# A change to a kernel

A Trainium2 kernel in raw Bass. Each change is traced through the code before it is run; then its result is given, and at the end why.

## The inputs

The reference program's inputs, by name, type and shape:

~~~text
x: float32 [64, 128, 128]
ctx_768: float32 [64, 77, 96]
L0_xattn_w_q: float32 [128, 1024]
L0_xattn_w_kv: float32 [96, 2048]
L0_xattn_w_out: float32 [1024, 128]
L0_xattn_b_out: float32 [128]
L0_ffn_router_w: float32 [8, 128]
L0_ffn_w1: float32 [8, 176, 128]
L0_ffn_w2: float32 [8, 128, 176]
L0_ffn_w3: float32 [8, 176, 128]
L0_ffn_sw1: float32 [176, 128]
L0_ffn_sw2: float32 [128, 176]
L0_ffn_sw3: float32 [176, 128]
~~~

## The kernel

This version passes the check below. Parts that the changes do not touch are left out, as marked.

~~~python
import numpy as np
import concourse.bass as bass
from concourse import mybir
from contextlib import ExitStack
NB, NQ, D = 64, 128, 128
NK, DC = 77, 96
H, DH = 16, 64
E, I = 8, 176
GB = 4
HK = H * NK
KR = 96
IC = I - 128
CG = 64
# ... lines 14 to 20 stand in the diff
TINY = 2.0 ** -60
BIG = 3.0e38
SX = 4096.0
CB = 8
# ... lines 25 to 39 left out
ROUTED = [g // 2 for g in PGRAN]
NR = sum(ROUTED)
NS = NB // GB
# ... lines 43 to 54 stand in the diff
                        mybir.dt.uint32, mybir.dt.int32)
    ACT, ALU, AX = mybir.ActivationFunctionType, mybir.AluOpType, mybir.AxisListType
    ds = bass.ds
    stack = ExitStack()
    with stack:
        def sb(name, shape, dt=F):
            return stack.enter_context(nc.sbuf_tensor(name, shape, dt))
        def bank(name):
            return stack.enter_context(nc.psum_tensor(name, [128, 512], F))
# ... lines 64 to 66 left out
        ys_d = [nc.dram_tensor(f"ys{p}", (PGRAN[p] * GRAN, D), F).ap() for p in range(NP)]
        xp_d = nc.dram_tensor("xp", (NB * NQ, 2 * D), HF).ap()
        X = sb("X", [128, NB, D])
        ctx_raw_t = sb("ctx_raw", [128, NB * NK])
        wv_hi = sb("wv_hi", [DC, H * DH], R)
        wv_lo = sb("wv_lo", [DC, H * DH], R)
        wo_hi = sb("wo_hi", [128, 8, D], HF)
        wo_lo = sb("wo_lo", [128, 8, D], HF)
        cg_hi = sb("cg_hi", [DC, GB * NK], R)
        cg_lo = sb("cg_lo", [DC, GB * NK], R)
        cv_hi = sb("cv_hi", [DC, 2, NK], R)
        cv_lo = sb("cv_lo", [DC, 2, NK], R)
# ... lines 79 to 83 left out
        v_hi = sb("v_hi", [KR, 2, H, DH + 1], HF)
        v_lo = sb("v_lo", [KR, 2, H, DH + 1], HF)
        O = sb("O", [128, 2, H * DH])
        O_hi = sb("O_hi", [128, H * DH], HF)
        O_lo = sb("O_lo", [128, H * DH], HF)
# ... lines 89 to 99 left out
        ident = sb("ident", [128, 128])
        hc = sb("hc", [128, 3, 128], HF)
        kc = sb("kc", [128, NKC])
        rw = sb("rw", [128, E])
# ... lines 104 to 113 stand in the diff
        lgc = sb("lgc", [128, 2, CB, E])
        pk = sb("pk", [128, 2, CB, E])
        rest = sb("rest", [128, CB, E])
# ... lines 117 to 122 left out
        prod = sb("prod", [128, 2, CB, E])
        pos = sb("pos", [128, NCH, 2 * CB], U)
        best = sb("best", [128, NCH, 2 * CB])
        posf = sb("posf", [128, NCH, 2 * CB])
        pos_y = sb("pos_y", [128, NCH, 2 * CB], U)
# ... lines 128 to 130 left out
        with ExitStack() as phase_a:
            def early(name, shape, dt=F):
                return phase_a.enter_context(nc.sbuf_tensor(name, shape, dt))
            a_hi = early("a_hi", [128, H * D], R)
            a_lo = early("a_lo", [128, H * D], R)
            G = early("G", [128, 2 * GB, H, NK])
# ... lines 137 to 147 left out
        siluC = sb("siluC", [128, 2, NT])
        HR = 3
        hA = sb("hA", [128, HR, NT])
# ... lines 151 to 156 stand in the diff
        wq_raw = O[0:DH, :, :].rearrange("p a n -> p (a n)")
        P_flat = P[:, :, :].rearrange("p a n -> p (a n)")
        wv_raw = P_flat[0:DC, 0:H * DH]
        X_flat = X[:, :, :].rearrange("p b n -> p (b n)")
        wk_raw = X_flat[0:DH, XP[2] * D:XP[2] * D + H * DC]
        w2_early = X_flat[:, XP[2] * D:XP[2] * D + 2 * WE]
        W13 = (E + 1) * (128 + CG)
        wo_raw = X_flat[:, XP[3] * D:XP[3] * D + H * DH]
        w1_raw = X_flat[:, XP[3] * D + H * DH:XP[3] * D + H * DH + W13]
        w3_raw = X_flat[:, XP[3] * D + H * DH + W13:XP[3] * D + H * DH + 2 * W13]
        G_flat = G[:, :, :, :].rearrange("p b h k -> p (b h k)")
        hid_h, tri_h, one_h = (hc[:, i, :] for i in range(3))
        SB = [bank(f"S{p}") for p in range(3)]
        QB = [bank(f"Q{p}") for p in range(2)]
# ... lines 171 to 177 stand in the diff
                 "a_G a_Vhi a_exp a_PThi a_Ohi a_xT a_cg a_cv a_x2h p_cv "
                 "d_max d_sub d_Vlo d_rec d_On d_PTlo d_res d_bn d_aggr d_cg d_tab d_step d_gate d_posy "
                 "p_ve p_rstd p_xb p_xln p_x2f p_x2lo p_lg p_M p_pos p_step p_Olo "
# ... lines 181 to 183 left out
        names += [f"sc{r}" for r in range(RING)] + [f"xp{r}" for r in range(4)] + [f"ga{r}" for r in range(YR)]
        s = {n: sem(n) for n in names}
        FIRST, LAST = -GB, NB + 1
# ... lines 187 to 192 left out
        def on(t, lo, hi):
            return lo <= t < hi
        def wait(eng, name, value):
            if value > 0:
                eng.wait_ge(s[name], value)
        def q_bank(j, c):
            return (5 * j + (0, 1, 3, 4)[c]) % 2
        def g_bank(t, k):
            if t < 0 and k == 3:
                return SB[(t - FIRST) % 3]
            return WB[(2, 0, 1, 0)[k]]
# ... lines 204 to 216 left out
        def scattered(eng, b):
            wait(eng, f"sc{b % RING}", 32 * (b // RING + 1))
# ... lines 219 to 232 left out
        def y_bank(m):
            return QB[1] if m > Y_TWO and m % 2 else WB[2]
# ... lines 235 to 247 left out
        for q in range(NS):
            ready = first_of(batch_part(q * GB) + 1) + LAG + 2
            free = max(free, ready) + PACE
# ... lines 251 to 255 left out
        def _(sp):
            for k, (lo, hi) in enumerate(((0, 4), (4, H))):
                sp.dma_start(wk_raw[:, lo * DC:hi * DC], wk_d[:, lo * DC:hi * DC]).then_inc(s[f"ld_qk{k}"], 16)
                sp.dma_start(wq_raw[:, lo * D:hi * D], wq_d[:, lo * D:hi * D]).then_inc(s[f"ld_qk{k}"], 16)
            for k, (lo, hi) in enumerate(CP):
# ... lines 261 to 271 stand in the diff
            sp.dma_start(w1_raw, w1_d).then_inc(s["ld_w1"], 16)
            sp.dma_start(w3_raw, w3_d).then_inc(s["ld_w3"], 16)
            sp.dma_start(kc[:, :], kc_d).then_inc(s["ld_kc"], 16)
            sp.dma_start(hc[:, :, :], hc_d).then_inc(s["ld_hc"], 16)
            def turn_heads(t):
                wait(sp, "s_out", t - 1)
                for name, half_, to, of in (("turn_hi", "a_Ohi", OT_hi, O_hi), ("turn_lo", "p_Olo", OT_lo, O_lo)):
                    sp.wait_ge(s[half_], 2 * t)
                    sp.dma_start(to[:, :, :], of[:, :], transpose=True).then_inc(s[name], 16)
# ... lines 281 to 286 left out
            def clear_edges(t):
                for p in range(NP):
                    i = t - TAB_SLOT[p] - TAB_PIECES + 2
                    if not on(i, 0, EDGE_SLOTS):
# ... lines 291 to 330 left out
            def store_out(i):
                k = ORDER[i]
                wait(sp, "e_X", i + 1)
# ... lines 334 to 345 stand in the diff
                if on(t, 1, NB + 1):
                    turn_heads(t)
                if on(t - 4, 0, NB):
# ... lines 349 to 355 left out
            for n in range(NI + LAG + 2):
                if on(n - LAG - 1, 0, NR):
# ... lines 358 to 362 left out
                if on(LAST + n - 8, LAST - 3, NB):
                    store_rows(LAST + n - 8)
            for i in OUT_ORDER:
                store_out(i)
            sp.wait_ge(s["st_out"], 16 * NS)
# ... lines 368 to 382 stand in the diff
                ins.then_inc(s["p_step"], 1)
                steps.append(1)
                pool.wait_ge(s["p_step"], len(steps))
# ... lines 386 to 390 left out
            def place(c, t):
# ... lines 392 to 394 left out
                step(pool.tensor_tensor(posx[:, :, :], now[:, T_RK:T_ALL].rearrange("p (b e) -> p b e", e=E),
                                        at.unsqueeze(1).broadcast_to([128, CB, E]), ALU.add))
                pool.tensor_tensor(base[:, c + 1, :], now[:, T_ALL:T_END], at, ALU.add).then_inc(s["p_base"], 1)
            def place_picks(c):
                for k in range(2):
                    step(pool.tensor_tensor(prod[:, k, :, :], pk[:, k, :, :], posx[:, :, :], ALU.mult))
                flat = prod[:, :, :, :].rearrange("p k b e -> p (k b) e")
# ... lines 402 to 406 left out
            def index(of, b, k):
                col = k * CB + b % CB
                return bass.IndirectOffsetOnAxis(ap=of[:, b // CB, col:col + 1], axis=0)
            def scatter(b, k):
                pool.indirect_dma_start(out=xs_d[batch_part(b)][:, :], out_offset=index(pos, b, k), in_=x2cat[:, b % RING, :],
                                        in_offset=None).then_inc(s[f"sc{b % RING}"], 16)
# ... lines 413 to 418 left out
            def x2_rows(t):
# ... lines 420 to 426 left out
                pool.tensor_scalar(x2f[:, b % 2, :], X[:, b, :], mv[:, k, 1, 0:1], rstd[:, k, 1:2],
                                   ALU.subtract, ALU.mult).then_inc(s["p_x2f"], 1)
            def x2_low(t):
                b = t - 4
                pool.wait_ge(s["a_x2h"], b + 1)
                pool.tensor_tensor(x2cat[:, b % RING, D:2 * D], x2f[:, b % 2, :], x2cat[:, b % RING, 0:D],
                                   ALU.subtract).then_inc(s["p_x2lo"], 1)
            def spread(t):
                lo, hi = 0 if t + 2 < NB else 1, 2 if t >= 3 else 1
                wait(pool, "d_aggr", t + 3)
                pool.tensor_scalar(ve[:, lo:hi], mv[:, t % 2, lo:hi, 1], EPS, 1.0 / (SX * SX), ALU.add, ALU.mult).then_inc(s["p_ve"], 1)
# ... lines 438 to 445 left out
            def x_loaded(eng, b):
                eng.wait_ge(s[f"ld_x{max(k for k in range(4) if XP[k] <= b)}"], 16)
            def O_low(t):
                for k in range(2):
# ... lines 450 to 452 left out
                    pool.tensor_tensor(O_lo[:, half_], O[:, (t + 1) % 2, half_], O_hi[:, half_], ALU.subtract).then_inc(s["p_Olo"], 1)
            def slot(t):
                if chunk_of(t, S_PLACE) is not None:
                    members(chunk_of(t, S_PLACE))
                if on(t, -1, NB - 1):
# ... lines 458 to 461 left out
                    pool.tensor_scalar(xln[:, (t + 1) % 2, :], X[:, t + 1, :], mv[:, k, 0, 0:1], rstd[:, k, 0:1],
                                       ALU.subtract, ALU.mult).then_inc(s["p_xln"], 1)
                    wait(pool, "a_cv", t + 2)
                    pool.tensor_tensor(cv_lo[:, (t + 1) % 2, :], ctx_raw[:, (t + 1) * NK:(t + 2) * NK],
                                       cv_hi[:, (t + 1) % 2, :].bitcast(F), ALU.subtract).then_inc(s["p_cv"], 1)
                if on(t - 4, 0, NB):
                    x2_rows(t)
                if on(t, 1, NB + 1):
                    if t == 1:
                        pool.wait_ge(s["ld_id"], 48)
                    x_loaded(pool, t - 1)
                    wait(pool, "d_res", t - 2)
                    pool.tensor_tensor(xb[:, (t + 1) % 2, :], X[:, t - 1, :], bo[:, :], ALU.add).then_inc(s["p_xb"], 1)
                if on(t, 1, NB + 1):
                    O_low(t)
                scatters(t)
                if on(t - 4, 0, NB):
                    x2_low(t)
                if on(t, -2, NB + 3):
                    spread(t)
                if on(t - 5, 0, NB):
                    logits_out(t)
                if chunk_of(t, S_PLACE) is not None:
# ... lines 485 to 503 stand in the diff
                        at = slice(0, CG) if w == 1 else slice(CG, 2 * CG)
                        pool.tensor_tensor(w13C["lo"][:, :, at], raw[:, WE:].rearrange("p (e n) -> p e n", n=CG),
                                           w13C["hi"][:, :, at], ALU.subtract).then_inc(s["w13_lo_done"], 1)
            for t in range(FIRST, LAST + 1):
# ... lines 508 to 528 left out
        def _(act):
            def context_high(t):
                act.wait_ge(s["ld_ctx0" if t == FIRST else "ld_ctx1"], 16)
# ... lines 532 to 534 left out
                act.activation(cg_hi[:, :], ctx_raw[:, ds((t + 4) * NK, GB * NK)], ACT.Copy).then_inc(s["a_cg"], 1)
            for q in range(4):
                act.wait_ge(s["a_mm"], q + 1)
                act.activation(a_hi[0:DC, q * 512:(q + 1) * 512], [*SB, QB[0]][q][0:DC, :], ACT.Copy,
# ... lines 539 to 544 stand in the diff
                if lo == 0:
                    wait(act, "s_S", 3 * t)
                if hi >= T_RK:
# ... lines 548 to 550 left out
                act.activation(xTm[:, (t + 1) % 2, lo:hi], x_bank(t)[:, lo:hi], ACT.Copy).then_inc(s["a_xT"], 1)
            def x2_high(t):
# ... lines 553 to 557 left out
                act.activation(x2cat[:, b % RING, 0:D], x2f[:, b % 2, :], ACT.Copy).then_inc(s["a_x2h"], 1)
            def slot(t):
                j = t % GB
                if on(t, -1, NB - 1):
                    wait(act, "s_V", 2 * t)
                    act.activation(cv_hi[:, (j + 1) % 2, :], ctx_raw[:, ds((t + 1) * NK, NK)], ACT.Copy).then_inc(s["a_cv"], 1)
                def v_high(k):
# ... lines 565 to 572 stand in the diff
                    act.activation(P[:, j % 2, lo * NK:hi * NK], P[:, j % 2, lo * NK:hi * NK], ACT.Exp).then_inc(s["a_exp"], 1)
                def g_out(k):
# ... lines 575 to 578 left out
                    act.activation(G[:, half_ * GB:half_ * GB + GB, 4 * j + k, :],
                                   g_bank(t, k)[:, 0:GB * NK].rearrange("p (b n) -> p b n", b=GB),
                                   ACT.Copy).then_inc(s["a_G"], 1)
                def pt_high(c):
# ... lines 583 to 587 left out
                    act.activation(pt_hi[0:NK, j % 2, c * 512:(c + 1) * 512], QB[q_bank(j, c)][0:NK, :],
                                   ACT.Copy).then_inc(s["a_PThi"], 1)
                def O_high(k):
# ... lines 591 to 594 left out
                    act.activation(O_hi[:, half_], O[:, (t + 1) % 2, half_], ACT.Copy).then_inc(s["a_Ohi"], 1)
                now, gon, old = on(t, 0, NB), on(t, FIRST, NB - GB), on(t, 1, NB + 1)
# ... lines 597 to 614 left out
                if on(t - 4, 0, NB):
                    x2_high(t)
                if gon:
                    g_out(3)
                if on(t + 1, FIRST, NB - GB) and j == GB - 1:
# ... lines 620 to 642 stand in the diff
                        act.activation(w13C["hi"][:, :, at], raw[:, WE:].rearrange("p (e n) -> p e n", n=CG),
                                       ACT.Copy).then_inc(s["w13_hi_done"], 1)
                if t == NB - 1:
                    act.wait_ge(s["ld_w2"], 16)
                    wait(act, "s_G", 4 * NB)
                    act.activation(w2[:, :], w2_raw[:, :], ACT.Copy, scale=fs[:, 10:11]).then_inc(s["w2_done"], 1)
            for t in range(FIRST, LAST + 1):
                slot(t)
            def gate_C(n):
                wait(act, "f_C", n + 1)
                wait(act, "e_hC", n - 1)
                act.activation(siluC[0:IC, n % 2, :], WB[1][0:IC, :], ACT.Silu, scale=fs[0:IC, 11:12]).then_inc(s["g_sC"], 1)
            def gate_A(n):
                wait(act, "f_A", n + 1)
                wait(act, "e_hA", n - 1)
                act.activation(siluA[:, n % 2, :], SB[n % 2][:, :], ACT.Silu, scale=fs[:, 11:12]).then_inc(s["g_sA"], 1)
            def result_out(m):
# ... lines 660 to 662 left out
                act.activation(ysb[:, m % 3, :], y_bank(m)[:, :], ACT.Copy).then_inc(s["g_y"], 1)
            for n in range(NI + LAG + 2):
                if on(n - LAG - 1, 0, NR):
# ... lines 666 to 672 left out
        def _(dve):
            def context_low(t):
                wait(dve, "a_cg", (t + 8) // GB)
                dve.tensor_tensor(cg_lo[:, :], ctx_raw[:, ds((t + 4) * NK, GB * NK)], cg_hi[:, :].bitcast(F),
# ... lines 677 to 685 stand in the diff
                                         a_hi[0:DC, q * 512:(q + 1) * 512].bitcast(F), ALU.mult,
                                         ALU.subtract).then_inc(s["a_lo_done"], 1)
                if q == 0:
                    dve.wait_ge(s["amax_zero"], 1)
                    largest_of(0)
                if q == 1:
# ... lines 692 to 748 stand in the diff
                dve.scalar_tensor_tensor(X[:, t - 2, :], WB[2][:, 0:D], so[:, 4:5], xb[:, t % 2, :], ALU.mult,
                                         ALU.add).then_inc(s["d_res"], 1)
            def moments(t):
# ... lines 752 to 754 left out
                if one:
                    dve.wait_ge(s[f"ld_x{max(k for k in range(4) if XP[k] <= t + 2)}"], 16)
                    last = dve.bn_stats(bn[:, 0, :], X[:, t + 2, :])
                if two:
                    wait(dve, "d_res", t - 2)
                    last = dve.bn_stats(bn[:, 1, :], X[:, t - 3, :])
# ... lines 761 to 774 left out
            def best_of(of, c, k):
                top_k = best[:, c, k * CB:(k + 1) * CB]
                step(dve.tensor_reduce(top_k, of, AX.X, ALU.max))
                step(dve.tensor_tensor(eqs[:, :, :], of, top_k.unsqueeze(2).broadcast_to([128, CB, E]), ALU.is_equal))
                step(dve.tensor_tensor(eqs[:, :, :], eqs[:, :, :],
                                       kc[:, K_RANK:K_RANK + CB * E].rearrange("p (b e) -> p b e", e=E), ALU.mult))
# ... lines 781 to 784 left out
            def choose(c, piece):
# ... lines 786 to 797 left out
                if piece == 3:
                    first_of_ties(1).then_inc(s["d_pick"], 1)
                    dve.tensor_scalar(best[:, c, :], best[:, c, :], fs[:, 15:16], None, ALU.mult).then_inc(s["d_gate"], 1)
            def tables(p, piece):
# ... lines 802 to 840 left out
                if piece == 7:
                    step(dve.tensor_tensor(cnt, cum, n, ALU.subtract))
                    step(dve.scalar_tensor_tensor(cnt, cnt, float(GRAN), k[:, K_CAP:K_CAP + E], ALU.mult, ALU.subtract))
                if piece == 8:
                    step(dve.tensor_copy(step_e[:, 0:1], cnt[:, 0:1]))
                    dve.tensor_tensor(step_e[:, 1:E], cnt[:, 1:E], cnt[:, 0:E - 1], ALU.subtract).then_inc(s["d_tab"], 1)
                if piece == 9:
                    dve.wait_ge(s["d_tab"], p + 1)
                    step(dve.tensor_tensor(shift, flat.unsqueeze(2).broadcast_to([128, wide, E]),
                                           k[:, K_CAP:K_CAP + E].unsqueeze(1).broadcast_to([128, wide, E]), ALU.is_ge))
                if piece == 10:
                    step(dve.tensor_tensor(shift, shift, step_e.unsqueeze(1).broadcast_to([128, wide, E]), ALU.mult))
                if piece == 11:
                    step(dve.tensor_reduce(f[:, 0:wide], shift, AX.X, ALU.add))
                    dve.tensor_tensor(pos_y[:, lo:hi, :].rearrange("p c i -> p (c i)"), flat, f[:, 0:wide], ALU.add).then_inc(s["d_posy"], 1)
            def slot(t):
                j = t % GB
                def piece_max(p):
                    lo, hi = SP[p]
                    wait(dve, "s_S", 3 * t + p + 1)
                    dve.tensor_reduce(top[:, j % 2, lo:hi], SB[p][:, 0:(hi - lo) * NK].rearrange("p (h k) -> p h k", k=NK),
                                      AX.X, ALU.max).then_inc(s["d_max"], 1)
                def piece_sub(p):
                    lo, hi = SP[p]
                    wait(dve, "d_max", 3 * t + p + 1)
                    if p == 0:
                        wait(dve, "s_PT", 4 * (t - 1))
                        if t in (0, 1):
                            dve.wait_ge(s["wv_lo_done"], 1)
                    dve.tensor_tensor(P[:, j % 2, lo * NK:hi * NK].rearrange("p (h k) -> p h k", k=NK),
                                      SB[p][:, 0:(hi - lo) * NK].rearrange("p (h k) -> p h k", k=NK),
                                      top[:, j % 2, lo:hi].unsqueeze(2).broadcast_to([128, hi - lo, NK]),
# ... lines 873 to 881 stand in the diff
                def sums(p):
                    lo, hi = OP[p]
                    wait(dve, "s_O", 3 * (t - 1) + p + 1)
                    dve.reciprocal(rec[:, (j + 1) % 2, lo:hi].unsqueeze(2), piece(p)[:, :, DH:DH + 1]).then_inc(s["d_rec"], 1)
                def normed(p):
# ... lines 887 to 889 left out
                    dve.tensor_tensor(O[:, (j + 1) % 2, lo * DH:hi * DH].rearrange("p (h n) -> p h n", n=DH),
                                      piece(p)[:, :, 0:DH],
                                      rec[:, (j + 1) % 2, lo:hi].unsqueeze(2).broadcast_to([128, hi - lo, DH]),
                                      ALU.mult).then_inc(s["d_On"], 1)
                def pt_low(c):
                    wait(dve, "a_PThi", 4 * t + c + 1)
                    dve.tensor_tensor(pt_lo[0:NK, j % 2, c * 512:(c + 1) * 512], QB[q_bank(j, c)][0:NK, :],
# ... lines 897 to 908 stand in the diff
                    sums(0); sums(1); normed(0); sums(2); normed(1); normed(2)
                if on(t, 0, NB):
                    pt_low(0); pt_low(1)
                if on(t, -2, NB + 3):
                    moments(t)
# ... lines 914 to 939 stand in the diff
            for t in range(FIRST, LAST + 1):
                slot(t)
# ... lines 942 to 947 left out
            def hidden_C(n):
# ... lines 949 to 953 left out
                dve.scalar_tensor_tensor(hC[0:IC, n % HR, :], WB[1][CG:CG + IC, :], fs[CG:CG + IC, 12:13], siluC[0:IC, n % 2, :],
                                         ALU.mult, ALU.mult).then_inc(s["e_hC"], 1)
            def hidden_A(n):
# ... lines 957 to 959 left out
                dve.scalar_tensor_tensor(hA[:, n % HR, :], (SB[2], WB[0])[n % 2][:, :], fs[:, 12:13], siluA[:, n % 2, :],
                                         ALU.mult, ALU.mult).then_inc(s["e_hA"], 1)
            def X4(q):
                return X[:, q * GB:(q + 1) * GB, :].rearrange("p b n -> p (b n)")
            def shared_add(i):
# ... lines 965 to 968 left out
                dve.scalar_tensor_tensor(X4(q), y_bank(NR + i)[:, :], fs[:, 14:15], X4(q), ALU.mult, ALU.add).then_inc(s["e_X"], 1)
            def add_gathered(q):
# ... lines 971 to 975 left out
                for k in range(2):
                    col = k * CB + q * GB % CB
                    gate = best[:, q * GB // CB, col:col + GB].unsqueeze(2).broadcast_to([128, GB, D])
                    dve.tensor_tensor(rows[k].rearrange("p (i n) -> p i n", n=D), rows[k].rearrange("p (i n) -> p i n", n=D), gate,
                                      ALU.mult).then_inc(s["e_add"], 1)
# ... lines 981 to 998 left out
        def _(pe):
# ... lines 1000 to 1010 left out
            def project(t):
                if on(t, FIRST, NB - GB):
                    wait(pe, "a_G", 4 * (t + 4) + 1)
                wait(pe, "d_res", t - 2)
                if t == 2:
                    pe.wait_ge(s["wo_lo_done"], 1)
                wait(pe, "turn_hi", 16 * (t - 1))
                wait(pe, "turn_lo", 16 * (t - 1))
                for c in range(8):
                    pe.matmul(WB[2][:, 0:D], OT_hi[:, c, :], wo_hi[:, c, :], start=(c == 0), stop=False)
                    pe.matmul(WB[2][:, 0:D], OT_hi[:, c, :], wo_lo[:, c, :], start=False, stop=False)
                    last = pe.matmul(WB[2][:, 0:D], OT_lo[:, c, :], wo_hi[:, c, :], start=False, stop=(c == 7))
                last.then_inc(s["s_out"], 1)
            def turn(t):
# ... lines 1025 to 1030 left out
                if x:
                    wait(pe, "p_xln", t + 2)
                    if t == -1:
                        pe.wait_ge(s["ld_id"], 48)
                    last = pe.transpose(to[:, 0:NQ], xln[:, (t + 1) % 2, :], ident[:, :])
                if x2:
                    wait(pe, "p_x2f", t - 3)
                    last = pe.transpose(to[:, T_X2:T_LG], x2f[:, t % 2, :], ident[:, :])
# ... lines 1039 to 1041 left out
                if pre:
# ... lines 1043 to 1047 left out
                    pe.matmul(to[:, T_RK:T_ALL], tri_h, flat, start=True, stop=False)
                    for i in range(1, CB):
                        pe.matmul(to[:, T_RK + i * E:T_ALL], one_h, flat[:, 0:(CB - i) * E], start=False, stop=(i == CB - 1))
# ... lines 1051 to 1056 stand in the diff
                    wait(pe, "a_xT", t + 1)
                    wait(pe, "a_G", 4 * (t - j) + 16)
                    half_ = (t // GB) % 2
                    for p, (lo, hi) in enumerate(SP):
                        wait(pe, "d_On", 3 * (t - 2) + p + 1)
                        pe.matmul(SB[p][:, 0:(hi - lo) * NK], xTm[:, j % 2, 0:NQ],
                                  G_flat[:, ds((half_ * GB + j) * HK + lo * NK, (hi - lo) * NK)],
                                  start=True, stop=True).then_inc(s["s_S"], 1)
                def values(k):
                    wait(pe, "p_cv", t + 1)
                    if k == 0:
                        wait(pe, "a_G", 4 * (t + 4) if on(t, FIRST, NB - GB) else 4 * NB)
                        if t >= NB - GB:
                            wait(pe, "d_Vlo", 2 * t)
                    if t == 0:
                        pe.wait_ge(s["wv_lo_done"], 1)
                        pe.wait_ge(s["a_G"], 16)
                    cols = slice(k * 512, (k + 1) * 512)
                    three(WB[k][0:NK, :], cv_hi[:, j % 2, :], cv_lo[:, j % 2, :], wv_hi[:, cols],
                          wv_lo[:, cols]).then_inc(s["s_V"], 1)
                def g_piece(k):
                    if k == 0:
# ... lines 1079 to 1084 stand in the diff
                        if on(t, 0, NB):
                            wait(pe, "d_Vlo", 2 * t + k)
                        else:
                            wait(pe, "a_G", 4 * (t + 3) + k + 1)
                    elif t < 0:
                        pe.wait_ge(s["a_lo_done"], 4)
                        wait(pe, "a_G", 4 * (t + 2))
                    else:
                        wait(pe, "a_G", 4 * (t + 4) + 2)
                    h = 4 * j + k
                    three(g_bank(t, k)[:, 0:GB * NK], a_hi[0:DC, h * D:(h + 1) * D], a_lo[0:DC, h * D:(h + 1) * D],
                          cg_hi[:, :], cg_lo[:, :]).then_inc(s["s_G"], 1)
                def pv(p):
                    lo, hi = OP[p]
                    b = (j + 1) % 2
                    if on(t, 0, NB):
# ... lines 1101 to 1103 left out
                    if p == 0:
                        wait(pe, "d_PTlo", 4 * t)
                        wait(pe, "d_Vlo", 2 * t)
                        if t == 1:
                            pe.wait_ge(s["ones_set"], 2)
                    for i, h in enumerate(range(lo, hi)):
                        out = SB[p][:, i * (DH + 1):(i + 1) * (DH + 1)]
                        ph, pl = (w[0:KR, b, h * NQ:(h + 1) * NQ] for w in (pt_hi, pt_lo))
                        pe.matmul(out, ph, v_hi[:, b, h, :], start=True, stop=False)
                        pe.matmul(out, ph, v_lo[:, b, h, :], start=False, stop=False)
                        last = pe.matmul(out, pl, v_hi[:, b, h, :], start=False, stop=True)
                    last.then_inc(s["s_O"], 1)
                def p_turn(c):
# ... lines 1117 to 1121 left out
                    for i in range(4):
                        h = 4 * c + i
                        last = pe.transpose(QB[q_bank(j, c)][0:NK, i * NQ:(i + 1) * NQ],
                                            P[:, j % 2, h * NK:(h + 1) * NK], ident[:, :])
                    last.then_inc(s["s_PT"], 1)
                now, gon, old = on(t, 0, NB), on(t, FIRST, NB - GB), on(t, 1, NB + 1)
# ... lines 1128 to 1139 left out
                if gon:
                    g_piece(2)
                if on(t, 2, LAST):
# ... lines 1143 to 1150 stand in the diff
                slot(t)
            def rows_turn(n):
                rows_loaded(pe, n)
# ... lines 1154 to 1178 left out
            def up_C(n, pieces_n):
# ... lines 1180 to 1183 left out
                if n == 0:
                    pe.wait_ge(s["d_Vlo"], 2 * NB)
# ... lines 1186 to 1188 left out
                up(WB[1], wC["hi"], wC["lo"], n, pieces_n).then_inc(s["f_C"], 1)
# ... lines 1190 to 1194 left out
            def up_B(n, pieces_n):
                wait(pe, "e_hA", n - 1)
                up((SB[2], WB[0])[n % 2], w13A[3, "hi"], w13A[3, "lo"], n, pieces_n).then_inc(s["f_B"], 1)
# ... lines 1198 to 1233 left out
def kernel(x, ctx_768, L0_xattn_w_q, L0_xattn_w_kv, L0_xattn_w_out, L0_xattn_b_out, L0_ffn_router_w,
# ... lines 1235 to 1244 left out
    third = np.concatenate([w2, sw2[None]]).transpose(0, 2, 1)
# ... lines 1246 to 1281 left out
~~~

## The check

Each version is built for the chip and then run in the instruction-level simulator with its race detector on. The run must end, and the outputs must be finite and agree with the reference within bounds. A version can fail by a data race, a semaphore race, a deadlock, NaN or inf, wrong values, a read of memory that it has not written, or a refusal by the build. The simulator fills memory that was never written with NaN and refuses most reads of bytes that still belong to an earlier tile.

## Change 1, to the kernel above

~~~diff
--- before.py
+++ after.py
@@ -14,7 +14,7 @@
 SP = [(0, 6), (6, 12), (12, 16)]
 CP = [(0, GB), (GB, 34), (34, NB)]
 OP = [(0, 6), (6, 11), (11, 16)]
-XP = [0, 4, 8, 28, NB]
+XP = [0, 4, 11, 29, NB]
 EPS = 1e-5
 VBOOST = 128.0
 WBOOST = 16384.0
@@ -43,12 +43,14 @@
 NI = NR + NS
 WE = (E + 1) * 128
 LAG = 2
+T_AMAX, T_POW = 320, 456
 T_X2 = 128
 T_LG = T_X2 + 128
 T_RK = T_LG + E
 T_ALL = T_RK + CB * E
 T_END = T_ALL + E
 S_CHOOSE, S_PLACE, S_SCATTER = CB + 5, CB + 9, CB + 11
+S_AMAX, S_W13 = 8, 11
 def program(nc, x_d, ctx_d, wq_d, wk_d, wv_d, wo_d, bo_d, rw_d, w1_d, w3_d, w2_d,
             ident_d, kc_d, hc_d, zero_d, out_d):
     F, R, HF, U, I32 = (mybir.dt.float32, mybir.dt.float32r, mybir.dt.float16,
@@ -104,10 +106,10 @@
         w13A = {(w, k): sb(f"w{w}A_{k}", [128, WE], HF) for w in (1, 3) for k in ("hi", "lo")}
         w13C = {k: sb(f"wC_{k}", [128, E + 1, 128], HF) for k in ("hi", "lo")}
         amax = sb("amax", [128, 4])
-        amall = sb("amall", [128, 4])
-        amax_o = sb("amax_o", [128, 2])
-        amax_f = sb("amax_f", [128, 4])
-        amall_f = sb("amall_f", [128, 4])
+        am3 = sb("am3", [128, 4])
+        amax_f = sb("amax_f", [128, 3, 3])
+        am3_f = sb("am3_f", [128, 4])
+        low3 = sb("low3", [4, 2])
         sc = sb("sc", [128, 8])
         so = sb("so", [128, 5])
         fs = sb("fs", [128, 24])
@@ -151,6 +153,7 @@
         hC = sb("hC", [128, HR, NT])
         xT = sb("xT", [128, 2, 2, NT], HF)
         xg_late = sb("xg_late", [128, XG - XG_EARLY, GB * 2 * D], HF)
+        wide3 = prod[:, :, :, :].rearrange("p k b e -> p (k b e)")
         Yr = w2_raw[:, 0:YR * 2 * GB * D].rearrange("p (r k n) -> p r k n", r=YR, k=2)
         ctx_raw = ctx_raw_t[0:DC, :]
         tabf = ctx_raw_t[:, 0:256 + max(PART) * 2 * E]
@@ -171,7 +174,7 @@
         WB = [bank(f"W{p}") for p in range(3)]
         names = ("ld_x0 ld_x1 ld_x2 ld_x3 ld_ctx0 ld_ctx1 ld_ctx2 ld_qk0 ld_qk1 ld_wv ld_wo ld_w1 ld_w3 ld_id "
                  "ld_w2e ld_w2 ld_kc ld_hc zs zx0 zx1 zx2 st_out "
-                 "amax_zero amax_done amax_all scale_step wv_lo_done amax_o_done amax_o_all wo_step "
+                 "amax_zero amax_done amax_all m_turn m_low m_wide m_pow scale_step wv_lo_done "
                  "wo_hi_done wo_lo_done a_mm a_hi_done a_lo_done wv_hi_done half_set ones_set pt_zero "
                  "amax_f_done amax_f_all f_step w13_scaled w13_hi_done w13_lo_done w2_done hC_zero "
                  "s_S s_V s_G s_O s_PT s_out s_xT turn_hi turn_lo "
@@ -261,11 +264,12 @@
                 sp.dma_start(ctx_raw[:, lo * NK:hi * NK], ctx_d[:, lo * NK:hi * NK]).then_inc(s[f"ld_ctx{k}"], 16)
                 if k == 0:
                     sp.dma_start(wv_raw, wv_d).then_inc(s["ld_wv"], 16)
-            sp.dma_start(X[:, 0:XP[1], :], x_d[:, 0:XP[1], :]).then_inc(s["ld_x0"], 16)
-            sp.dma_start(ident[:, :], ident_d).then_inc(s["ld_id"], 16)
+                    sp.dma_start(X[:, 0:XP[1], :], x_d[:, 0:XP[1], :]).then_inc(s["ld_x0"], 16)
+                    sp.dma_start(ident[:, :], ident_d).then_inc(s["ld_id"], 16)
+                if k == 1:
+                    sp.dma_start(wo_raw, wo_d).then_inc(s["ld_wo"], 16)
             sp.dma_start(bo[:, :], bo_d).then_inc(s["ld_id"], 16)
             sp.dma_start(rw[:, :], rw_d).then_inc(s["ld_id"], 16)
-            sp.dma_start(wo_raw, wo_d).then_inc(s["ld_wo"], 16)
             sp.dma_start(X[:, XP[1]:XP[2], :], x_d[:, XP[1]:XP[2], :]).then_inc(s["ld_x1"], 16)
             sp.wait_ge(s["a_mm"], 4)
             sp.dma_start(w2_early, w2_d).then_inc(s["ld_w2e"], 16)
@@ -334,12 +338,12 @@
                 wait(sp, "e_add", 4 * (k + 1))
                 sp.dma_start(out_d[:, k * GB:(k + 1) * GB, :], X[:, k * GB:(k + 1) * GB, :]).then_inc(s["st_out"], 16)
             for t in range(1, LAST + 1):
-                if t == 2:
-                    sp.wait_ge(s["amax_f_done"], 1)
+                if t == 4:
+                    sp.wait_ge(s["amax_f_done"], 3)
                     sp.dma_start(X[:, XP[2]:XP[3], :], x_d[:, XP[2]:XP[3], :]).then_inc(s["ld_x2"], 16)
                     for p in range(NP):
                         sp.dma_start(xs_d[p][E * CAP:E * CAP + E * GRAN, :], zero_d).then_inc(s["zs"], 16)
-                if t == 12:
+                if t == 18:
                     sp.wait_ge(s["w13_lo_done"], 4)
                     sp.wait_ge(s["wo_lo_done"], 1)
                     sp.dma_start(X[:, XP[3]:, :], x_d[:, XP[3]:, :]).then_inc(s["ld_x3"], 16)
@@ -368,15 +372,15 @@
         @block.gpsimd
         def _(pool):
             pool.memset(half[:, :], -0.5).then_inc(s["half_set"], 1)
-            pool.memset(amax[:, :], 0.0).then_inc(s["amax_zero"], 1)
+            pool.memset(am3[:, :], 0.0).then_inc(s["amax_zero"], 1)
             pool.memset(v_lo[:, :, :, :], 0.0).then_inc(s["ones_set"], 1)
             pool.memset(v_hi[:, :, :, :], 1.0).then_inc(s["ones_set"], 1)
             pool.wait_ge(s["ones_set"], 2)
             for pt in (pt_hi, pt_lo):
                 pool.memset(pt[64:KR, :, :].rearrange("p a n -> p (a n)").bitcast(F), 0.0).then_inc(s["pt_zero"], 1)
             pool.wait_ge(s["pt_zero"], 2)
-            pool.wait_ge(s["amax_done"], 4)
-            nc.gpsimd.partition_all_reduce(amall[:, :], amax[:, :], 128, bass.bass_isa.ReduceOp.max).then_inc(s["amax_all"], 1)
+            pool.wait_ge(s["wv_hi_done"], 1)
+            pool.tensor_tensor(wv_lo[:, :], wv_raw, wv_hi[:, :].bitcast(F), ALU.subtract).then_inc(s["wv_lo_done"], 1)
             pool.wait_ge(s["half_set"], 1)
             steps = []
             def step(ins):
@@ -485,19 +489,11 @@
                     place(chunk_of(t, S_PLACE), t)
                 if chunk_of(t, S_PLACE + 1) is not None:
                     place_picks(chunk_of(t, S_PLACE + 1))
-                if t == 1:
-                    pool.wait_ge(s["amax_o_done"], 1)
-                    nc.gpsimd.partition_all_reduce(amax_o[:, 1:2], amax_o[:, 0:1], 128,
-                                                   bass.bass_isa.ReduceOp.max).then_inc(s["amax_o_all"], 1)
-                if t == 4:
-                    pool.wait_ge(s["amax_f_done"], 3)
-                    nc.gpsimd.partition_all_reduce(amall_f[:, 0:3], amax_f[:, 0:3], 128,
-                                                   bass.bass_isa.ReduceOp.max).then_inc(s["amax_f_all"], 1)
-                if on(t, 7, 11):
-                    w = 1 if t < 9 else 3
+                if on(t, S_W13 + 2, S_W13 + 6):
+                    w = 1 if t < S_W13 + 4 else 3
                     raw = w1_raw if w == 1 else w3_raw
-                    pool.wait_ge(s["w13_hi_done"], t - 6)
-                    if t in (7, 9):
+                    pool.wait_ge(s["w13_hi_done"], t - S_W13 - 1)
+                    if t in (S_W13 + 2, S_W13 + 4):
                         pool.tensor_tensor(w13A[w, "lo"][:, :], raw[:, 0:WE], w13A[w, "hi"][:, :],
                                            ALU.subtract).then_inc(s["w13_lo_done"], 1)
                     else:
@@ -539,6 +535,8 @@
                                scale=DH ** -0.5 / SX).then_inc(s["a_hi_done"], 1)
                 if q == 1:
                     context_high(FIRST)
+            act.wait_ge(s["ld_wv"], 16)
+            act.activation(wv_hi[:, :], wv_raw, ACT.Copy).then_inc(s["wv_hi_done"], 1)
             def turn_out(t):
                 lo, hi = turn_cols(t)
                 act.wait_ge(s["s_xT"], turn_count(t))
@@ -565,8 +563,11 @@
                     wait(act, "s_V", 2 * t + k + 1)
                     if k == 0:
                         wait(act, "s_O", 3 * (t - 1))
+                    if t == 0:
+                        act.wait_ge(s["scale_step"], 3)
                     act.activation(v_hi[0:NK, j % 2, 8 * k:8 * k + 8, 0:DH],
-                                   WB[k][0:NK, :].rearrange("p (h n) -> p h n", h=8), ACT.Copy).then_inc(s["a_Vhi"], 1)
+                                   WB[k][0:NK, :].rearrange("p (h n) -> p h n", h=8), ACT.Copy,
+                                   scale=sc[0:NK, 6:7]).then_inc(s["a_Vhi"], 1)
                 def exps(p):
                     lo, hi = SP[p]
                     wait(act, "d_sub", 3 * t + p + 1)
@@ -620,23 +621,19 @@
                     context_high(t + 1)
                 if now:
                     pt_high(2); pt_high(3)
-                if t == FIRST + 2:
-                    act.wait_ge(s["scale_step"], 7)
-                    act.wait_ge(s["ld_wv"], 16)
-                    act.activation(wv_hi[:, :], wv_raw, ACT.Copy, scale=sc[0:DC, 4:5]).then_inc(s["wv_hi_done"], 1)
-                if t == 1:
-                    act.wait_ge(s["wo_step"], 4)
+                if t == 0:
+                    act.wait_ge(s["scale_step"], 6)
                     act.activation(wo_hi[:, :, :], wo_raw.rearrange("p (c n) -> p c n", c=8), ACT.Copy,
                                    scale=so[:, 3:4]).then_inc(s["wo_hi_done"], 1)
-                if t in (5, 7):
+                if t in (S_W13, S_W13 + 2):
                     act.wait_ge(s["f_step"], 4)
-                    raw, k = (w1_raw, 0) if t == 5 else (w3_raw, 1)
+                    raw, k = (w1_raw, 0) if t == S_W13 else (w3_raw, 1)
                     act.activation(raw, raw, ACT.Copy, scale=fs[:, 8 + k:9 + k]).then_inc(s["w13_scaled"], 1)
-                if on(t, 6, 10):
-                    w = 1 if t < 8 else 3
+                if on(t, S_W13 + 1, S_W13 + 5):
+                    w = 1 if t < S_W13 + 3 else 3
                     raw = w1_raw if w == 1 else w3_raw
                     act.wait_ge(s["w13_scaled"], 1 if w == 1 else 2)
-                    if t in (6, 8):
+                    if t in (S_W13 + 1, S_W13 + 3):
                         act.activation(w13A[w, "hi"][:, :], raw[:, 0:WE], ACT.Copy).then_inc(s["w13_hi_done"], 1)
                     else:
                         at = slice(0, CG) if w == 1 else slice(CG, 2 * CG)
@@ -677,9 +674,11 @@
                                   ALU.subtract).then_inc(s["d_cg"], 1)
             def largest_of(k):
                 dve.wait_ge(s["ld_wv" if k == 3 else f"ld_ctx{k}"], 16)
-                data = wv_raw if k == 3 else ctx_raw[:, CP[k][0] * NK:CP[k][1] * NK]
-                dve.tensor_reduce(amax[0:DC, k:k + 1], data, AX.X, ALU.max,
-                                  apply_absolute_value=True).then_inc(s["amax_done"], 1)
+                if k == 3:
+                    out, data = am3[0:DC, 1:2], wv_raw
+                else:
+                    out, data = amax[0:DC, k:k + 1], ctx_raw[:, CP[k][0] * NK:CP[k][1] * NK]
+                dve.tensor_reduce(out, data, AX.X, ALU.max, apply_absolute_value=True).then_inc(s["amax_done"], 1)
             for q in range(4):
                 dve.wait_ge(s["a_hi_done"], q + 1)
                 dve.scalar_tensor_tensor(a_lo[0:DC, q * 512:(q + 1) * 512], [*SB, QB[0]][q][0:DC, :], DH ** -0.5 / SX,
@@ -692,57 +691,56 @@
                     context_low(FIRST)
                 if q == 2:
                     largest_of(3)
+            def largest_set():
+                largest_of(1)
+                dve.wait_ge(s["ld_wo"], 16)
+                dve.tensor_reduce(am3[:, 2:3], wo_raw, AX.X, ALU.max, apply_absolute_value=True).then_inc(s["amax_done"], 1)
+                largest_of(2)
+                dve.wait_ge(s["amax_done"], 5)
+                dve.tensor_reduce(am3[0:DC, 0:1], amax[0:DC, 0:3], AX.X, ALU.max).then_inc(s["amax_all"], 1)
+            def powers(n):
+                dve.wait_ge(s["m_turn"], n)
+                dve.tensor_reduce(low3[0:3, 0:1], WB[2][0:3, T_AMAX:T_AMAX + 128], AX.X, ALU.max).then_inc(s["m_low"], 1)
+                dve.wait_ge(s["m_low"], 2 * n - 1)
+                dve.tensor_scalar(low3[0:3, 1:2], low3[0:3, 0:1], TINY, None, ALU.max).then_inc(s["m_low"], 1)
+                dve.wait_ge(s["m_low"], 2 * n)
+                dve.tensor_scalar(wide3[0:3, :].bitcast(U), low3[0:3, 1:2].bitcast(U).broadcast_to([3, 128]), 0x7F800000, None,
+                                  ALU.bitwise_and).then_inc(s["m_wide"], 1)
             def scales():
-                largest_of(1)
-                largest_of(2)
-                dve.wait_ge(s["amax_all"], 1)
-                dve.tensor_reduce(sc[:, 0:1], amall[:, 0:3], AX.X, ALU.max).then_inc(s["scale_step"], 1)
-                dve.tensor_copy(sc[:, 1:2], amall[:, 3:4]).then_inc(s["scale_step"], 1)
+                dve.wait_ge(s["m_pow"], 1)
+                dve.tensor_copy(sc[:, 0:3], WB[2][:, T_POW:T_POW + 3]).then_inc(s["scale_step"], 1)
+                dve.wait_ge(s["scale_step"], 1)
+                dve.reciprocal(sc[:, 3:6], sc[:, 0:3]).then_inc(s["scale_step"], 1)
                 dve.wait_ge(s["scale_step"], 2)
-                dve.tensor_scalar(sc[:, 0:2], sc[:, 0:2], TINY, None, ALU.max).then_inc(s["scale_step"], 1)
-                dve.wait_ge(s["scale_step"], 3)
-                dve.tensor_scalar(sc[:, 2:4].bitcast(U), sc[:, 0:2].bitcast(U), 0x7F800000, None,
-                                  ALU.bitwise_and).then_inc(s["scale_step"], 1)
+                dve.tensor_scalar(sc[:, 6:7], sc[:, 3:4], sc[:, 4:5], VBOOST, ALU.mult, ALU.mult).then_inc(s["scale_step"], 1)
+                dve.tensor_scalar(sc[:, 7:8], sc[:, 0:1], sc[:, 1:2], 1.0 / VBOOST, ALU.mult, ALU.mult).then_inc(s["scale_step"], 1)
                 dve.wait_ge(s["scale_step"], 4)
-                dve.tensor_scalar(sc[:, 5:6], sc[:, 2:3], sc[:, 3:4], 1.0 / VBOOST, ALU.mult, ALU.mult).then_inc(s["scale_step"], 1)
-                dve.reciprocal(sc[:, 6:8], sc[:, 2:4]).then_inc(s["scale_step"], 1)
+                dve.tensor_scalar(so[:, 4:5], sc[:, 2:3], sc[:, 7:8], 1.0 / WBOOST, ALU.mult, ALU.mult).then_inc(s["scale_step"], 1)
+                dve.tensor_scalar(so[:, 3:4], sc[:, 5:6], WBOOST, None, ALU.mult).then_inc(s["scale_step"], 1)
                 dve.wait_ge(s["scale_step"], 6)
-                dve.tensor_scalar(sc[:, 4:5], sc[:, 6:7], sc[:, 7:8], VBOOST, ALU.mult, ALU.mult).then_inc(s["scale_step"], 1)
-            def scale_out():
-                dve.wait_ge(s["amax_o_all"], 1)
-                dve.tensor_scalar(so[:, 0:1], amax_o[:, 1:2], TINY, None, ALU.max).then_inc(s["wo_step"], 1)
-                dve.wait_ge(s["wo_step"], 1)
-                dve.tensor_scalar(so[:, 1:2].bitcast(U), so[:, 0:1].bitcast(U), 0x7F800000, None,
-                                  ALU.bitwise_and).then_inc(s["wo_step"], 1)
-                dve.wait_ge(s["wo_step"], 2)
-                dve.reciprocal(so[:, 2:3], so[:, 1:2]).then_inc(s["wo_step"], 1)
-                dve.wait_ge(s["wo_step"], 3)
-                dve.tensor_scalar(so[:, 3:4], so[:, 2:3], WBOOST, None, ALU.mult).then_inc(s["wo_step"], 1)
-                dve.tensor_scalar(so[:, 4:5], so[:, 1:2], sc[:, 5:6], 1.0 / WBOOST, ALU.mult, ALU.mult).then_inc(s["wo_step"], 1)
-                dve.wait_ge(s["wo_step"], 5)
             def ffn_largest(k):
-                name, data = (("ld_w2e", w2_early), ("ld_w1", w1_raw), ("ld_w3", w3_raw))[k]
-                col = (2, 0, 1)[k]
+                name, data = (("ld_w2e", w2_early), ("ld_w1", w1_raw), ("ld_w3", w3_raw))[k // 3]
+                group, third = (2, 0, 1)[k // 3], data.shape[1] // 3
                 dve.wait_ge(s[name], 16)
-                dve.tensor_reduce(amax_f[:, col:col + 1], data, AX.X, ALU.max,
+                dve.tensor_reduce(amax_f[:, group, k % 3:k % 3 + 1], data[:, k % 3 * third:(k % 3 + 1) * third], AX.X, ALU.max,
                                   apply_absolute_value=True).then_inc(s["amax_f_done"], 1)
+                if k == 8:
+                    dve.wait_ge(s["amax_f_done"], 9)
+                    dve.tensor_reduce(am3_f[:, 0:3], amax_f[:, :, :], AX.X, ALU.max).then_inc(s["amax_f_all"], 1)
             def ffn_scales():
-                dve.wait_ge(s["amax_f_all"], 1)
-                dve.tensor_scalar(fs[:, 0:3], amall_f[:, 0:3], TINY, None, ALU.max).then_inc(s["f_step"], 1)
+                dve.wait_ge(s["m_pow"], 2)
+                dve.tensor_copy(fs[:, 0:3], WB[2][:, T_POW:T_POW + 3]).then_inc(s["f_step"], 1)
                 dve.wait_ge(s["f_step"], 1)
-                dve.tensor_scalar(fs[:, 0:3].bitcast(U), fs[:, 0:3].bitcast(U), 0x7F800000, None,
-                                  ALU.bitwise_and).then_inc(s["f_step"], 1)
-                dve.wait_ge(s["f_step"], 2)
                 dve.reciprocal(fs[:, 4:7], fs[:, 0:3]).then_inc(s["f_step"], 1)
+                dve.tensor_scalar(fs[:, 11:12], fs[:, 0:1], 1.0 / (WBOOST * SX), None, ALU.mult).then_inc(s["f_step"], 1)
                 dve.wait_ge(s["f_step"], 3)
                 dve.tensor_scalar(fs[:, 8:11], fs[:, 4:7], WBOOST, None, ALU.mult).then_inc(s["f_step"], 1)
-                dve.tensor_scalar(fs[:, 11:12], fs[:, 0:1], 1.0 / (WBOOST * SX), None, ALU.mult).then_inc(s["f_step"], 1)
                 dve.tensor_scalar(fs[:, 12:13], fs[:, 4:5], 0.5 / (WBOOST * SX), None, ALU.mult).then_inc(s["f_step"], 1)
                 dve.tensor_scalar(fs[:, 13:14], fs[:, 0:1], fs[:, 1:2], 2.0 / WBOOST, ALU.mult, ALU.mult).then_inc(s["f_step"], 1)
-                dve.wait_ge(s["f_step"], 7)
+                dve.wait_ge(s["f_step"], 6)
                 dve.tensor_scalar(fs[:, 14:15], fs[:, 13:14], fs[:, 2:3], None, ALU.mult).then_inc(s["f_step"], 1)
                 dve.tensor_scalar(fs[:, 15:16], fs[:, 13:14], fs[:, 2:3], 1.0 / SX, ALU.mult, ALU.mult).then_inc(s["f_step"], 1)
-                dve.wait_ge(s["f_step"], 9)
+                dve.wait_ge(s["f_step"], 8)
             def residual(t):
                 wait(dve, "s_out", t - 1)
                 wait(dve, "p_xb", t - 1)
@@ -873,9 +871,9 @@
                                       ALU.subtract).then_inc(s["d_sub"], 1)
                 def v_low(k):
                     wait(dve, "a_Vhi", 2 * t + k + 1)
-                    dve.tensor_tensor(v_lo[0:NK, j % 2, 8 * k:8 * k + 8, 0:DH],
-                                      WB[k][0:NK, :].rearrange("p (h n) -> p h n", h=8),
-                                      v_hi[0:NK, j % 2, 8 * k:8 * k + 8, 0:DH], ALU.subtract).then_inc(s["d_Vlo"], 1)
+                    dve.scalar_tensor_tensor(v_lo[0:NK, j % 2, 8 * k:8 * k + 8, 0:DH],
+                                             WB[k][0:NK, :].rearrange("p (h n) -> p h n", h=8), sc[0:NK, 6:7],
+                                             v_hi[0:NK, j % 2, 8 * k:8 * k + 8, 0:DH], ALU.mult, ALU.subtract).then_inc(s["d_Vlo"], 1)
                 def piece(p):
                     lo, hi = OP[p]
                     return SB[p][:, 0:(hi - lo) * (DH + 1)].rearrange("p (h n) -> p h n", n=DH + 1)
@@ -897,12 +895,10 @@
                                       pt_hi[0:NK, j % 2, c * 512:(c + 1) * 512], ALU.subtract).then_inc(s["d_PTlo"], 1)
                 if on(t, 3, NB + 3):
                     residual(t - 1)
+                if t == 0:
+                    scales()
                 if on(t, 0, NB):
                     piece_max(0); piece_max(1); piece_sub(0); piece_max(2); piece_sub(1); piece_sub(2)
-                if t == 2:
-                    dve.wait_ge(s["wo_hi_done"], 1)
-                    dve.scalar_tensor_tensor(wo_lo[:, :, :], wo_raw.rearrange("p (c n) -> p c n", c=8), so[:, 3:4],
-                                             wo_hi[:, :, :], ALU.mult, ALU.subtract).then_inc(s["wo_lo_done"], 1)
                 if on(t, 0, NB):
                     v_low(0); v_low(1)
                 if on(t, 1, NB + 1):
@@ -914,26 +910,25 @@
                 for piece_ in range(4):
                     if chunk_of(t, S_CHOOSE + piece_) is not None:
                         choose(chunk_of(t, S_CHOOSE + piece_), piece_)
+                if t == -1:
+                    largest_set()
+                    powers(1)
                 if on(t + 1, FIRST, NB - GB) and j == GB - 1:
                     context_low(t + 1)
                 if on(t, 0, NB):
                     pt_low(2); pt_low(3)
-                if t == FIRST:
-                    scales()
                 if t == 0:
-                    dve.wait_ge(s["ld_wo"], 16)
-                    dve.tensor_reduce(amax_o[:, 0:1], wo_raw, AX.X, ALU.max,
-                                      apply_absolute_value=True).then_inc(s["amax_o_done"], 1)
+                    ffn_largest(0); ffn_largest(1)
                 if t == 1:
-                    scale_out()
-                if on(t, 1, 4):
-                    ffn_largest(t - 1)
-                if t == 4:
+                    dve.wait_ge(s["wo_hi_done"], 1)
+                    dve.scalar_tensor_tensor(wo_lo[:, :, :], wo_raw.rearrange("p (c n) -> p c n", c=8), so[:, 3:4],
+                                             wo_hi[:, :, :], ALU.mult, ALU.subtract).then_inc(s["wo_lo_done"], 1)
+                if on(t, 2, S_AMAX + 1):
+                    ffn_largest(t)
+                if t == S_AMAX + 1:
+                    powers(2)
+                if t == S_AMAX + 2:
                     ffn_scales()
-                if t == FIRST + 3:
-                    dve.wait_ge(s["wv_hi_done"], 1)
-                    dve.scalar_tensor_tensor(wv_lo[:, :], wv_raw, sc[0:DC, 4:5], wv_hi[:, :].bitcast(F), ALU.mult,
-                                             ALU.subtract).then_inc(s["wv_lo_done"], 1)
                 for p in range(NP):
                     if on(t - TAB_SLOT[p], 0, TAB_PIECES):
                         tables(p, t - TAB_SLOT[p])
@@ -1051,6 +1046,14 @@
                     for i in range(CB):
                         last = pe.matmul(to[:, T_ALL:T_END], one_h, mh[:, i, :], start=(i == 0), stop=(i == CB - 1))
                 last.then_inc(s["s_xT"], 1)
+            def amax_turn(n, of, ready):
+                pe.wait_ge(s[ready], 1)
+                if n == 1:
+                    pe.wait_ge(s["a_G"], 4 * (GB - 1) + 1)
+                pe.transpose(WB[2][0:3, T_AMAX:T_AMAX + 128], of[:, 0:3], ident[:, :]).then_inc(s["m_turn"], 1)
+            def amax_spread(n):
+                pe.wait_ge(s["m_wide"], n)
+                pe.matmul(WB[2][:, T_POW:T_POW + 3], wide3[0:3, :], ident[0:3, 0:3], start=True, stop=True).then_inc(s["m_pow"], 1)
             def slot(t):
                 j = t % GB
                 def scores():
@@ -1079,6 +1082,8 @@
                         wait(pe, "d_cg", (t + 8) // GB)
                         wait(pe, "d_res", t - 2)
                         wait(pe, "a_G", 4 * (t + 3) + 1)
+                        if t == 0:
+                            pe.wait_ge(s["scale_step"], 1)
                         if t < 0:
                             pe.wait_ge(s["a_lo_done"], t - FIRST + 1)
                     elif k < 3:
@@ -1143,8 +1148,16 @@
                     project(t)
                 if any(turns(t)):
                     turn(t)
+                if t == -1:
+                    amax_turn(1, am3, "amax_all")
+                if t == S_AMAX + 1:
+                    amax_turn(2, am3_f, "amax_f_all")
+                if t == S_AMAX + 2:
+                    amax_spread(2)
                 if gon:
                     g_piece(3)
+                if t == -1:
+                    amax_spread(1)
                 if now:
                     p_turn(2); p_turn(3)
             for t in range(FIRST, LAST):
~~~

### Trace

1. Hunks in order.
- `XP` becomes [0, 4, 11, 29, 64]; this moves the staging views `wk_raw`, `w2_early`, `wo_raw`, `w1_raw`, `w3_raw` inside X.
- New constants `T_AMAX, T_POW = 320, 456`, `S_AMAX, S_W13 = 8, 11`.
- Buffers: `amall`, `amax_o`, `amall_f` go; `am3`, `am3_f`, `low3` come; `amax_f` becomes [128,3,3]; `wide3` aliases `prod`.
- Semaphores: `m_turn m_low m_wide m_pow` come; `amax_o_done amax_o_all wo_step` go.
- SP: load order changes; the x2 load moves to t=4 and x3 to t=18.
- Pool: all-reduces go; `wv_lo` is made in the prologue; the w13 low parts move to t=13..16.
- ACT: `wv_hi` is unscaled and in the prologue; `v_high` scales by `sc[0:NK, 6:7]`; `wo_hi` at t=0; w13 at 11..15.
- DVE: `largest_set`, `powers`, new `scales`, `ffn_largest` in nine thirds, `v_low` with a scale.
- PE: `amax_turn`, `amax_spread` on WB[2]; a wait in `g_piece(0)`.

2. Views in X. `XP[2]*D` = 1408. `wk_raw` ends at 1408+1536 = 2944. `w2_early` has 2·9·128 = 2304 columns and ends at 3712 = 29·128. `wo_raw` runs 3712..4736, `w1_raw` (1728) to 6464, `w3_raw` to 8192 = 64·128, the exact end of X. The x1 load covers 512..1408. No overlap.

3. Can the x2 load overwrite `w2_early` too soon? SP waits `amax_f_done` 3. DVE runs `ffn_largest` k=0,1 at t=0 and k=2 at t=2; these have k//3 = 0, all of `w2_early` (third = 768). All increments are DVE's. Row 11 is first wanted by `moments(9)`. The x3 load waits `w13_lo_done` 4 (Pool t=16) and `wo_lo_done`; row 29 is wanted at t=27. Closed.

4. `am3`: Pool zeroes it and DVE waits `amax_zero` before its first write. Column 1 comes from `largest_of(3)`, column 2 from `wo_raw` on 128 rows, and column 0 on 96 rows from `amax[0:DC, 0:3]`, whose three columns are all written. `amax` is no longer zeroed, but only those rows are read. The count is 0, 3, 1, wo, 2 = five, matching `wait_ge(s["amax_done"], 5)`. `am3_f[:, 0:3]` is written on 128 rows after `amax_f_done` 9 (k=0..8, last at t=8). No unwritten byte reaches the transposes.

5. PE at t=-1. `turn(-1)` has waited `ld_id` 48 (ident, bo, rw). `amax_turn(1)` waits `amax_all` and `a_G` ≥ 13: slots -4..-2 give 12, the 13th is `g_out(0)` of t=-1, so ACT has left WB[2]. The transpose puts [3,128] at columns 320..448, beyond G's 308. DVE `powers(1)` waits `m_turn` 1 and reads it. PE runs `g_piece(3)` in SB[0], then `amax_spread(1)` after `m_wide` 1, when DVE's read has finished. DVE `scales` at t=0 waits `m_pow` 1; PE's next use of WB[2], `g_piece(0)` at t=0, waits `scale_step` 1. No bank conflict.

6. Does t=-1 cycle? DVE waits on PE's `amax_turn`; PE there waits on DVE's `amax_all`, issued earlier, and on ACT's `g_out(0)`. `turn(-1)` needs Pool's `p_xln` 1, from moments issued before `largest_set`. `context_low(0)` follows `powers(1)` and needs ACT's context copy, which at most needs G pieces PE issues before `amax_spread(1)`. The ctx and wo loads precede SP's `a_mm` wait. No cycle.

7. PE at t=9. `project(9)` waits `d_res` 7, so residual(8) has read WB[2], and `a_G` 53, so ACT has read piece 0. `amax_turn(2)` then writes WB[2]. Can residual(9), which of PE needs only `s_out` 8, read the bank meanwhile? It is in DVE slot 10; DVE ends slot 9 with `powers(2)`, which waits `m_turn` 2. Ordered. `g_piece(0)` of t=10 waits `d_res` 8, after that residual and hence after the powers read.

8. PE at t=10. `amax_spread(2)` follows `project(10)` and waits `m_wide` 2. `ffn_scales` waits `m_pow` 2 and copies, and residual(10) comes in DVE slot 11. `g_piece(0)` at t=11 waits `d_res` 9. Ordered. The Trainium skill's PSUM page says a first matmul clears bits over the whole bank; no accumulation group is open here, since the project group stops at c=7 and the spread has start and stop both set.

9. The bank of `turn` (`x_bank`) is in a left-out line. `q_bank` offsets 0, 1, 3, 4 of five leave 2 in QB, which suggests QB; the verdict does not rest on WB[2] there.

10. `wide3` is `prod`: 2·8·8 = 128 columns, fp32. Pool first writes it in `place_picks` at t=18. PE's last read is `m_pow` 2, then f_step 4, then ACT w13, then Pool's `w13_hi_done` wait at t=13. `powers(2)` rewriting it follows DVE's `m_pow` 1 wait. `low3` is stepped by m_low 1,2 then 3,4, matching 2n-1 and 2n; its rewrite at n=2 is likewise after m_pow 1.

11. Legality. The transpose takes [128,3] with the identity to [3,128]. The spread has K=3, M=128, N=3, fp32 both sides; output[m,n] = power n, since each sum has one nonzero term, a power of two. `bitwise_and` has uint32 on both sides. `v_low` has one PSUM input, one SBUF tensor and a pointer scalar, all at partition 0. Pool's `wv_lo` reads SBUF only.

12. Values. sc 3:6 are reciprocals, sc6 = VBOOST/(p0·p1), sc7 its inverse, so4 = p2·sc7/WBOOST, so3 = WBOOST/p2: the old products, with the power of two moved from `wv` to V. The first read of sc6 is ACT's at t=0 after `scale_step` 3 (copy 1, reciprocal 2, sc6 3); `v_low` follows the final wait on 6. `wo_hi` waits 6. f_step: copy 1, reciprocal 2, fs11 3, fs8:11 4, fs12 5, fs13 6, then 8; ACT's wait for 4 still means fs8:11. DVE makes each dependent step wait: by the Trainium skill's Vector page, its DRAIN does not make a read after write safe.

13. `wv_raw` lies in P. `wv_hi` (ACT, after `ld_wv`), then Pool's `wv_lo`, then `wv_lo_done`, which `piece_sub(0)` awaits at t=0 and 1 and `values` at t=0. DVE's own reduction precedes by `amax_done` 5.

14. The w13 shift: ACT scales w1 at 11 and w3 at 13; high parts 12..15 give counts 1..4; Pool at 13..16 waits t-12 = 1..4. Branches (12,14) and (13,15) select A alike. `wo_lo` at DVE t=1 waits `wo_hi_done` from ACT t=0, and `project(2)` waits `wo_lo_done`. Closed.

15. Space: buffers grow by about 20 bytes per partition; one more semaphore. Small.

16. Nothing found stays open beyond left-out lines. The riskiest access is `amax_turn(2)` into WB[2] right after `project(9)`, closed by `dve.wait_ge(s["m_turn"], n)` ahead of residual(9). The forecast is a pass.

Verdict before the run: it passes the check (chance of passing: 88 in 100).

### Result

The version passed the check. It also gave the right result on a Trainium2 chip.

## Why change 1 passed

A near version failed with a data race:

~~~text
PsumBankConflict: PSUM bank conflict (core 0): PE WRITE(W2) and the earlier Activation READ(W2) both use PSUM bank 7, partitions 0-31, and nothing orders them: the earlier instruction is Activation instruction #20 and engine PE is only synchronized with Activation instructions through #17.
Prior Instruction I-5506 : ACT Activation wait:S[s_G]>=13 out=[dt.float32@G_set+924:[[9856, 128], [1232, 4], [1, 77]]] in=[dt.float32@W2_set:[[512, 128], [1, 308]], 0, 1, 0] func=ActivationFunctionType.Copy  update:S[a_G]++1
[cut]
~~~

From that version to this one:

~~~diff
--- before.py
+++ after.py
@@ -1049,11 +1049,9 @@
             def amax_turn(n, of, ready):
                 pe.wait_ge(s[ready], 1)
-                if n == 2:
-                    wait(pe, "m_wide", 1)
+                if n == 1:
+                    pe.wait_ge(s["a_G"], 4 * (GB - 1) + 1)
                 pe.transpose(WB[2][0:3, T_AMAX:T_AMAX + 128], of[:, 0:3], ident[:, :]).then_inc(s["m_turn"], 1)
             def amax_spread(n):
                 pe.wait_ge(s["m_wide"], n)
-                if n == 2:
-                    pe.wait_ge(s["scale_step"], 1)
                 pe.matmul(WB[2][:, T_POW:T_POW + 3], wide3[0:3, :], ident[0:3, 0:3], start=True, stop=True).then_inc(s["m_pow"], 1)
             def slot(t):
@@ -1085,4 +1083,6 @@
                         wait(pe, "d_res", t - 2)
                         wait(pe, "a_G", 4 * (t + 3) + 1)
+                        if t == 0:
+                            pe.wait_ge(s["scale_step"], 1)
                         if t < 0:
                             pe.wait_ge(s["a_lo_done"], t - FIRST + 1)
~~~

The tightest place is PE's slot -1. `g_bank` gives `WB[2]` to piece 0, so `g_out(0)` reads columns 0 to 307 of that bank on ACT while PE goes on to `amax_turn(1)`, which writes from column 320. Separate columns do not help: by the Trainium skill's PSUM page, two engines in one bank and quadrant collide whatever the addresses.

`pe.wait_ge(s["a_G"], 4 * (GB - 1) + 1)` keeps it right. Slots -4 to -2 give 12 increments; the 13th is `g_out(0)` of slot -1.

The near version lacked that wait. Its message shows an ACT Copy reading W2 after `s_G>=13`, incrementing `a_G`, with PE synchronized only through Activation #17 and not #20. The PE write is likely the transpose in `amax_turn(1)`; the printed `g_piece` waits before it reach `a_G` 11 at most (piece 2).

The same edit moves `scale_step` 1 from `amax_spread(2)` to `g_piece(0)` at t=0. That orders PE's next write of `WB[2]` after the DVE copy in `scales`. Without it a second conflict is likely, but the near version stopped earlier, so that is not run. `m_wide` 1, dropped from `amax_turn(2)`, is already awaited by PE in `amax_spread(1)`.

The trace in hindsight. The forecast was right. Step 5 decided it: it counted 12 plus 1 for `a_G` and named the `scale_step` wait before `g_piece(0)`, the two lines that the near version lacked. Step 16 put the greatest risk on `amax_turn(2)`; the near run failed at a read belonging to slot -1, the first use.

Step 2 is false in "No overlap": `wk_raw` covers X columns 1408 to 2943 on 64 rows and `w2_early` covers 1408 to 3711, so they share 1536 columns. `sp.wait_ge(s["a_mm"], 4)` before the `w2_early` load orders them.

Step 9 was a guess about the left-out `x_bank`, and step 6 leaned on partly left-out slot order; the pass shows no conflict or deadlock there in the simulator. The chip's right result was observed separately.

To carry over. When a new PE write borrows free columns of a PSUM bank, order it against every other-engine access to that bank and quadrant: count the semaphore up to the last access that comes before it, make an access that comes after it wait for it (as `powers(2)` does ahead of residual(9)), and order PE's next write there after the reader of the borrowed columns.
